# A change to a kernel

A Trainium2 kernel in raw Bass for eight cores. Each change is traced through the code before it is run; then its result is given, and at the end why.

## The inputs

The reference program's inputs, by name, type and shape, before any split over the cores:

~~~text
x: float32 [2, 2048, 512]
ctx_768: float32 [2, 77, 384]
L0_xattn_norm_g: float32 [512]
L0_xattn_norm_b: float32 [512]
L0_xattn_tnorm_g: float32 [384]
L0_xattn_tnorm_b: float32 [384]
L0_xattn_Wq: float32 [512, 512]
L0_xattn_bq: float32 [512]
L0_xattn_Wk: float32 [384, 512]
L0_xattn_bk: float32 [512]
L0_xattn_Wv: float32 [384, 512]
L0_xattn_bv: float32 [512]
L0_ffn_U1: float32 [512, 128]
L0_ffn_V1: float32 [128, 2048]
L0_ffn_b1: float32 [2048]
L0_ffn_U2: float32 [2048, 128]
L0_ffn_V2: float32 [128, 512]
L0_ffn_b2: float32 [512]
~~~

## The kernel

This version passes the check below.

~~~python
from contextlib import ExitStack
import numpy as np
import concourse.bass as bass
from concourse import mybir
ALU = mybir.AluOpType
ACT = mybir.ActivationFunctionType
AX = mybir.AxisListType
F32 = mybir.dt.float32
F32R = mybir.dt.float32r
P = 128
CORES = 8
EPS = 1e-5
HEADS = 16
DMA = 16
VECS = (("ng", 4), ("nb", 4), ("tg", 3), ("tb", 3), ("bq", 4), ("bk", 4), ("b1", 16))
def xattn_ffn(nc, x, ctx, vecs, rows, Wq, Wk, Wv, U1, V1, U2, V2, out):
    TB, D = x.shape
    N, L = ctx.shape
    F = V1.shape[1]
    RANK = V2.shape[0]
    HD = D // HEADS
    DC, LC, FC, TT = D // P, L // P, F // P, TB // P
    J = P // HD
    G = HEADS // J
    TH = TB // 2
    FP = FC // 2
    SCALE = float(HD) ** -0.5
    RING = 3
    HOLD = 3
    assert TB == 512 and D == 512 and RANK == P and J == 4 and DC == G
    with ExitStack() as stack:
        def sb(name, shape, dt=F32):
            return stack.enter_context(nc.sbuf_tensor(name, shape, dt))
        def sem(name):
            return stack.enter_context(nc.semaphore(name))
        xs = sb("xs", [P, TT, D])
        xn = sb("xn", [P, TT, D])
        x1 = sb("x1", [P, TT, D])
        xt = sb("xt", [P, DC, TB])
        wq = sb("wq", [P, G, DC * P])
        wk = sb("wk", [P, LC, D])
        wv = sb("wv", [P, LC, D])
        u1 = sb("u1", [P, DC, RANK])
        u1_chunks = sb("u1_chunks", [P, RANK])
        v1 = sb("v1", [P, F])
        u2 = sb("u2", [P, FC, RANK])
        v2 = sb("v2", [P, D])
        qh = sb("qh", [P, G, TB], F32R)
        ql = sb("ql", [P, G, TB], F32R)
        kf = sb("kf", [P, G, N])
        kbd = sb("kbd", [P, G, J * N], F32R)
        kh = sb("kh", [P, G, N], F32R)
        kl = sb("kl", [P, G, N], F32R)
        c_raw = sb("c_raw", [N, L])
        c_nrm = sb("c_nrm", [N, L])
        c_t = sb("c_t", [P, LC, N])
        vs = sb("vs", [N, D])
        ones = sb("ones", [N, G, HD])
        w = sb("w", [N, 2, HEADS, TH])
        yt = sb("yt", [P, 2, G, TH])
        mid = sb("mid", [P, 2, TB], F32R)
        mid2 = sb("mid2", [P, TB])
        hs = sb("hs", [P, HOLD, 2, 2 * TH], F32R)
        v1s = sb("v1s", [P, 2, F], F32R)
        u2s = sb("u2s", [P, 2, FC, RANK], F32R)
        row_v = sb("row_v", [N, D])
        row_o = sb("row_o", [P, D])
        vec = sb("vec", [P, sum(n for _, n in VECS)])
        ident = sb("ident", [P, P])
        select_raw = sb("select_raw", [P, G])
        mhalf = sb("mhalf", [P, 2])
        inv_d = sb("inv_d", [P, 1])
        bks = sb("bks", [P, G])
        table = sb("table", [P, 1])
        mneg = sb("mneg", [P, TT, P])
        mneg_t = sb("mneg_t", [P, TB], F32R)
        select = sb("select", [P, G, N], F32R)
        rinv = sb("rinv", [P, TT, HEADS])
        cst = sb("cst", [N, 6]); cmv = sb("cmv", [N, 2]); cvar = sb("cvar", [N, 1]); crs = sb("crs", [N, 1])
        st1 = sb("st1", [P, TT, 6]); mv1 = sb("mv1", [P, TT, 2]); var1 = sb("var1", [P, TT]); rs1 = sb("rs1", [P, TT])
        st2 = sb("st2", [P, TT, 6]); mv2 = sb("mv2", [P, TT, 2]); var2 = sb("var2", [P, TT]); rs2 = sb("rs2", [P, TT])
        y = xn
        x1b = xn
        x1t = xt
        sums = wk[:, 0, :].rearrange("p (a t) -> p a t", a=2)
        p_sb, mid_f = wk[:, 1, :], wk[:, 2, :]
        h = wv[:, 0:2, :]
        xo = xs
        col, at = {}, 0
        for name, n in VECS:
            col[name] = vec[:, at:at + n]
            at += n
        quad = stack.enter_context(nc.psum_tensor("quad", [P, J, 512], F32))
        high = [stack.enter_context(nc.psum_tensor(f"bank{i}", [P, 512], F32))[:] for i in range(J, 8)]
        bank = [quad[:, i, :] for i in range(J)] + high
        ctx_bank, key_bank, val_bank, mean_bank = bank[5], bank[4], bank[6], bank[5]
        turn_bank = [bank[0:2], bank[4:6]]
        q_bank = [[bank[6], bank[7], bank[6], bank[7]], [bank[7]] * G]
        max_bank = bank[0:4]
        turned_max = bank[0]
        y_bank = [[bank[4], bank[5]], [bank[0], bank[1]]]
        sum_bank = [bank[6], bank[2]]
        yb_bank = [[bank[4], bank[5]], [bank[3], bank[0]]]
        back_bank = [[bank[6], bank[4]], [bank[1], bank[0]]]
        p_bank = [bank[5], bank[1]]
        rsb_bank = [bank[6], bank[3]]
        h_bank = [bank[4], bank[7], bank[5]]
        u2_bank = [bank[6], bank[2]]
        out_bank = [bank[3], bank[0], bank[1], bank[6]]
        ctx_in = sem("ctx_in"); vec_in = sem("vec_in"); rowv_in = sem("rowv_in"); rowo_in = sem("rowo_in")
        x_in = [sem(f"x_in{t}") for t in range(TT)]
        wq_in = [sem(f"wq_in{g}") for g in range(G)]
        wk_in = [sem(f"wk_in{c}") for c in range(LC)]
        wv_in = sem("wv_in"); u1_in = sem("u1_in"); v1_in = sem("v1_in"); u2_in = sem("u2_in"); v2_in = sem("v2_in")
        out_done = sem("out_done")
        consts = sem("consts"); ident_done = sem("ident_done"); zeroed = sem("zeroed"); ones_done = sem("ones_done")
        select_sum = sem("select_sum"); select_done = sem("select_done")
        ctx_step = sem("ctx_step"); ctx_rstd = sem("ctx_rstd"); ctx_norm = sem("ctx_norm")
        ct_full = sem("ct_full"); ct_done = sem("ct_done")
        st1_done = sem("st1_done"); mv1_done = sem("mv1_done"); ln1_var = sem("ln1_var"); ln1_rstd = sem("ln1_rstd")
        norm_done = sem("norm_done"); xt_full = sem("xt_full"); xt_act = sem("xt_act"); xt_dve = sem("xt_dve")
        k_full = sem("k_full"); bks_done = sem("bks_done"); kf_done = sem("kf_done")
        kh_done = sem("kh_done"); kbd_dve = sem("kbd_dve"); kbd_act = sem("kbd_act"); kl_done = sem("kl_done")
        v_full = sem("v_full"); v_done = sem("v_done")
        u1_sum = sem("u1_sum"); mean_full = sem("mean_full"); u1_done = sem("u1_done")
        q_full = sem("q_full"); q_hi = sem("q_hi"); q_lo = sem("q_lo")
        max_full = sem("max_full"); max_done = sem("max_done"); mt_full = sem("mt_full"); mt_done = sem("mt_done")
        sc_full = sem("sc_full"); exp_done = sem("exp_done")
        y_full = sem("y_full"); sum_full = sem("sum_full"); yt_done = sem("yt_done"); sums_done = sem("sums_done")
        sb_full = sem("sb_full"); yb_full = sem("yb_full"); rinv_done = sem("rinv_done"); div_done = sem("div_done")
        x1_done = sem("x1_done"); st2_done = sem("st2_done"); mv2_done = sem("mv2_done")
        ln2_var = sem("ln2_var"); ln2_rstd = sem("ln2_rstd"); rsb_full = sem("rsb_full")
        back_full = sem("back_full"); x1t_done = sem("x1t_done")
        p_full = sem("p_full"); p_copy = sem("p_copy"); mid_f_done = sem("mid_f_done"); mid_hi = sem("mid_hi")
        mid_done = sem("mid_done")
        v1_hi = sem("v1_hi"); v1_lo = sem("v1_lo"); u2_hi = sem("u2_hi"); u2_lo = sem("u2_lo")
        h_full = sem("h_full"); gelu_done = sem("gelu_done"); h_hi_act = sem("h_hi_act"); h_hi_dve = sem("h_hi_dve")
        h_lo = sem("h_lo"); h_used = sem("h_used")
        mid2_done = sem("mid2_done"); x1b_done = sem("x1b_done"); out_full = sem("out_full"); out_sum = sem("out_sum")
        def half_cols(half):
            return slice(TH * half, TH * (half + 1))
        def tile_cols(t):
            return slice(P * t, P * (t + 1))
        block = stack.enter_context(nc.Block())
        @block.sync
        def _(sp):
            sp.dma_start(c_raw[:], ctx).then_inc(ctx_in, DMA)
            for t in range(2):
                sp.dma_start(xs[:, t, :], x[P * t:P * (t + 1), :]).then_inc(x_in[t], DMA)
            sp.dma_start(vec[:], vecs).then_inc(vec_in, DMA)
            for c in range(LC):
                sp.dma_start(wk[:, c, :], Wk[:, c, :]).then_inc(wk_in[c], DMA)
            for g in range(G):
                sp.dma_start(wq[:, g, :], Wq[g]).then_inc(wq_in[g], DMA)
            for t in range(2, TT):
                sp.dma_start(xs[:, t, :], x[P * t:P * (t + 1), :]).then_inc(x_in[t], DMA)
            sp.dma_start(wv[:], Wv).then_inc(wv_in, DMA)
            sp.dma_start(row_v[:], rows[:, 0:D].to_broadcast([N, D])).then_inc(rowv_in, DMA)
            sp.dma_start(u1[:], U1).then_inc(u1_in, DMA)
            sp.dma_start(v1[:], V1).then_inc(v1_in, DMA)
            sp.dma_start(u2[:], U2).then_inc(u2_in, DMA)
            sp.dma_start(v2[:], V2).then_inc(v2_in, DMA)
            sp.dma_start(row_o[:], rows[:, D:2 * D].to_broadcast([P, D])).then_inc(rowo_in, DMA)
            for t in range(TT):
                sp.wait_ge(out_sum, t + 1)
                sp.dma_start(out[P * t:P * (t + 1), :], xo[:, t, :]).then_inc(out_done, DMA)
            sp.wait_ge(out_done, DMA * TT)
        @block.tensor
        def _(pe):
            def warm_up(n):
                for _ in range(n):
                    pe.matmul(key_bank[:, 0:P], ident[:], ident[:], start=True, stop=True)
            def turn(t):
                half, i = divmod(t, 2)
                pe.wait_ge(norm_done, t + 1)
                if t == 2:
                    pe.wait_ge(ct_done, LC)
                    pe.wait_ge(kf_done, 1)
                for c in range(DC):
                    o = turn_bank[half][c // 2]
                    at = TH * (c % 2) + P * i
                    mm = pe.transpose(o[:, at:at + P], xn[:, t, P * c:P * (c + 1)], ident[:])
                    if i == 1 and c % 2 == 1:
                        mm.then_inc(xt_full, 1)
            def keys(c):
                pe.wait_ge(wk_in[c], DMA)
                pe.wait_ge(ct_done, c + 1)
                for g in range(G):
                    mm = pe.matmul(key_bank[:, N * g:N * (g + 1)], wk[:, c, P * g:P * (g + 1)], c_t[:, c, :],
                                   start=(c == 0 and g == 0), stop=(c == LC - 1 and g == G - 1))
                if c == LC - 1:
                    mm.then_inc(k_full, 1)
            def values(c):
                if c == 0:
                    pe.wait_ge(wv_in, DMA)
                    pe.wait_ge(q_lo, G - 1)
                mm = pe.matmul(val_bank[0:N, :], c_t[:, c, :], wv[:, c, :], start=(c == 0), stop=(c == LC - 1))
                if c == LC - 1:
                    mm.then_inc(v_full, 1)
            def mean_u1():
                pe.wait_ge(u1_sum, 1)
                pe.wait_ge(xt_dve, 4)
                pe.matmul(mean_bank[:, 0:RANK], inv_d[:].to_broadcast([P, P]), u1_chunks[:], start=True,
                          stop=True).then_inc(mean_full, 1)
            def project_q(half, g):
                o = q_bank[half][g]
                n = G * half + g
                if half == 0:
                    pe.wait_ge(wq_in[g], DMA)
                if half == 0 and g >= 2:
                    pe.wait_ge(q_lo, n - 1)
                if half == 1:
                    pe.wait_ge(q_lo, n)
                for i, c in enumerate((0, 2, 1, 3)):
                    if g == 0:
                        pe.wait_ge(xt_dve if c >= 2 else xt_act, 2 * half + i // 2 + 1)
                    mm = pe.matmul(o[:, 0:TH], wq[:, g, P * c:P * (c + 1)], xt[:, c, half_cols(half)],
                                   start=(i == 0), stop=(i == DC - 1))
                mm.then_inc(q_full, 1)
            def max_pass(half, g):
                n = G * half + g
                pe.wait_ge(q_hi, n + 1)
                if n == 0:
                    pe.wait_ge(kbd_dve, 2)
                    pe.wait_ge(kbd_act, 2)
                if half == 1 and g == 0:
                    pe.wait_ge(exp_done, G)
                for k in range(2):
                    t, s = 2 * half + k, 2 * g + k
                    if s >= 4:
                        pe.wait_ge(max_done, 2 * G * half + s - 3)
                    pe.matmul(max_bank[s % 4][:, 0:J * N], qh[:, g, tile_cols(t)], kbd[:, g, :],
                              start=True, stop=True).then_inc(max_full, 1)
            def turn_max(half):
                pe.wait_ge(max_done, 2 * G * (half + 1))
                for k in range(2):
                    mm = pe.transpose(turned_max[:, P * k:P * (k + 1)], mneg[:, 2 * half + k, :], ident[:])
                mm.then_inc(mt_full, 1)
            def scores(half, pair):
                if half or pair:
                    pe.wait_ge(exp_done, G * half + 2 * pair)
                if pair == 0:
                    pe.wait_ge(mt_done, half + 1)
                    pe.wait_ge(q_lo, G * half + G)
                if half == 0 and pair == 0:
                    pe.wait_ge(select_done, 1)
                    pe.wait_ge(kl_done, 1)
                tokens = half_cols(half)
                for i in range(2):
                    g = 2 * pair + i
                    at = slice(TH * i, TH * (i + 1))
                    for j in range(J):
                        r = slice(HD * j, HD * (j + 1))
                        pe.matmul(quad[0:N, j, at], kbd[r, g, N * j:N * (j + 1)], qh[r, g, tokens], start=True, stop=False)
                    for j in range(J):
                        r = slice(HD * j, HD * (j + 1))
                        pe.matmul(quad[0:N, j, at], kl[r, g, :], qh[r, g, tokens], start=False, stop=False)
                    for j in range(J):
                        r = slice(HD * j, HD * (j + 1))
                        pe.matmul(quad[0:N, j, at], kbd[r, g, N * j:N * (j + 1)], ql[r, g, tokens], start=False, stop=False)
                    for j in range(J):
                        r = slice(HD * j, HD * (j + 1))
                        mm = pe.matmul(quad[0:N, j, at], select[r, g, :], mneg_t[r, tokens], start=False, stop=True)
                mm.then_inc(sc_full, 1)
            def weights_values(half, g):
                pe.wait_ge(exp_done, G * half + (g + 1 if half == 0 else G))
                if half == 0 and g == 0:
                    pe.wait_ge(v_done, 1)
                    pe.wait_ge(ones_done, G)
                    pe.wait_ge(u1_done, 1)
                at = slice(TH * (g % 2), TH * (g % 2 + 1))
                for j in range(J):
                    hd = J * g + j
                    mm = pe.matmul(y_bank[half][g // 2][HD * j:HD * (j + 1), at], vs[:, HD * hd:HD * (hd + 1)],
                                   w[:, half, hd, :], start=True, stop=True)
                if g % 2:
                    mm.then_inc(y_full, 1)
                for j in range(J):
                    hd = J * g + j
                    mm = pe.matmul(sum_bank[half][HD * j:HD * (j + 1), 0:TH], ones[:, g, :], w[:, half, hd, :],
                                   start=(g == 0), stop=(g == G - 1))
                if g == G - 1:
                    mm.then_inc(sum_full, 1)
            def turn_y(half):
                pe.wait_ge(sums_done, half + 1)
                for k in range(2):
                    mm = pe.transpose(sum_bank[half][:, P * k:P * (k + 1)], sums[:, half, P * k:P * (k + 1)], ident[:])
                mm.then_inc(sb_full, 1)
                pe.wait_ge(yt_done, 2 * half + 2)
                for k in range(2):
                    for g in range(G):
                        mm = pe.transpose(yb_bank[half][k][:, P * g:P * (g + 1)], yt[:, half, g, P * k:P * (k + 1)],
                                          ident[:])
                    mm.then_inc(yb_full, 1)
            def turn_back(t):
                half, k = divmod(t, 2)
                pe.wait_ge(x1_done, t + 1)
                if t == 0:
                    pe.wait_ge(rinv_done, 2)
                for c in range(DC):
                    mm = pe.transpose(back_bank[half][k][:, P * c:P * (c + 1)], x1[:, t, P * c:P * (c + 1)], ident[:])
                mm.then_inc(back_full, 1)
            def down1(half):
                pe.wait_ge(x1t_done, 2 * half + 2)
                if half == 0:
                    pe.wait_ge(u1_done, 1)
                for c in range(DC):
                    mm = pe.matmul(p_bank[half][:, 0:TH], u1[:, c, :], x1t[:, c, half_cols(half)],
                                   start=(c == 0), stop=(c == DC - 1))
                mm.then_inc(p_full, 1)
            def spread_rstd(half):
                pe.wait_ge(ln2_rstd, half + 1)
                for k in range(2):
                    t = 2 * half + k
                    mm = pe.matmul(rsb_bank[half][:, P * k:P * (k + 1)], rs2[:, t:t + 1].to_broadcast([P, P]), ident[:],
                                   start=True, stop=True)
                mm.then_inc(rsb_full, 1)
            def hidden(half, pair):
                n = FP * half + pair
                if pair == 0:
                    pe.wait_ge(mid_hi, half + 1)
                if n == 0:
                    pe.wait_ge(v1_lo, 4)
                if n == 1:
                    pe.wait_ge(q_lo, 2 * G)
                if n == 2:
                    pe.wait_ge(mid_done, 1)
                if n >= RING:
                    pe.wait_ge(gelu_done, 2 * (n + 1 - RING))
                for i in range(2):
                    cols = slice(P * (2 * pair + i), P * (2 * pair + i + 1))
                    o = h_bank[n % RING][:, TH * i:TH * (i + 1)]
                    pe.matmul(o, v1s[:, 0, cols], mid[:, 0, half_cols(half)], start=True, stop=False)
                    pe.matmul(o, v1s[:, 1, cols], mid[:, 0, half_cols(half)], start=False, stop=False)
                    if pair == 0:
                        pe.wait_ge(mid_done, half + 1)
                    mm = pe.matmul(o, v1s[:, 0, cols], mid[:, 1, half_cols(half)], start=False, stop=True)
                mm.then_inc(h_full, 1)
            def down2(half, pair):
                n = FP * half + pair
                if half == 0:
                    pe.wait_ge(h_hi_act, pair + 1)
                else:
                    pe.wait_ge(h_hi_dve, pair + 1)
                if n == 0:
                    pe.wait_ge(u2_lo, 4)
                o = u2_bank[half][:, 0:TH]
                for i in range(2):
                    f = 2 * pair + i
                    for part in range(2):
                        pe.matmul(o, u2s[:, part, f, :], hs[:, n % HOLD, 0, TH * i:TH * (i + 1)],
                                  start=(f == 0 and part == 0), stop=False)
                pe.wait_ge(h_lo, n + 1)
                for i in range(2):
                    f = 2 * pair + i
                    mm = pe.matmul(o, u2s[:, 0, f, :], hs[:, n % HOLD, 1, TH * i:TH * (i + 1)],
                                   start=False, stop=(f == FC - 1))
                mm.then_inc(h_used, 1)
            def up2(t):
                pe.wait_ge(mid2_done, t + 1)
                if t == 0:
                    pe.wait_ge(v2_in, DMA)
                    pe.wait_ge(mid_done, 2)
                if t == 3:
                    pe.wait_ge(mid2_done, 2)
                pe.matmul(out_bank[t][:], mid2[:, tile_cols(t)], v2[:], start=True, stop=True).then_inc(out_full, 1)
            pe.wait_ge(ident_done, 1)
            warm_up(9)
            pe.wait_ge(ctx_norm, 1)
            for c in range(LC):
                mm = pe.transpose(ctx_bank[:, N * c:N * (c + 1)], c_nrm[:, P * c:P * (c + 1)], ident[0:N, 0:N])
            mm.then_inc(ct_full, 1)
            warm_up(2)
            turn(0)
            keys(0)
            turn(1)
            keys(1)
            keys(2)
            project_q(0, 0)
            project_q(0, 1)
            max_pass(0, 0)
            project_q(0, 2)
            max_pass(0, 1)
            project_q(0, 3)
            max_pass(0, 2)
            turn(2)
            turn(3)
            max_pass(0, 3)
            values(0)
            values(1)
            turn_max(0)
            values(2)
            scores(0, 0)
            project_q(1, 0)
            scores(0, 1)
            mean_u1()
            project_q(1, 1)
            for g in range(G):
                weights_values(0, g)
            project_q(1, 2)
            max_pass(1, 0)
            turn_y(0)
            max_pass(1, 1)
            project_q(1, 3)
            turn_back(0)
            max_pass(1, 2)
            turn_back(1)
            max_pass(1, 3)
            down1(0)
            spread_rstd(0)
            turn_max(1)
            scores(1, 0)
            hidden(0, 0)
            scores(1, 1)
            hidden(0, 1)
            hidden(0, 2)
            for g in range(G):
                weights_values(1, g)
            down2(0, 0)
            hidden(0, 3)
            turn_y(1)
            for pair in range(1, FP):
                down2(0, pair)
                if pair + RING < FP:
                    hidden(0, pair + RING)
                if pair == 3:
                    turn_back(2)
                if pair == 4:
                    turn_back(3)
                if pair == 5:
                    down1(1)
                    spread_rstd(1)
            for pair in range(RING):
                hidden(1, pair)
            for pair in range(FP):
                down2(1, pair)
                if pair == 1:
                    up2(0)
                    up2(1)
                if pair + RING < FP:
                    hidden(1, pair + RING)
            up2(2)
            up2(3)
        @block.scalar
        def _(act):
            def turned(half):
                act.wait_ge(xt_full, 2 * half + 1)
                for c in range(2):
                    act.activation(xt[:, c, half_cols(half)], turn_bank[half][0][:, TH * c:TH * (c + 1)], ACT.Identity,
                                   bias=col["nb"][:, c:c + 1], scale=col["ng"][:, c:c + 1]).then_inc(xt_act, 1)
            def query(half, g):
                act.wait_ge(q_full, G * half + g + 1)
                act.activation(qh[:, g, half_cols(half)], q_bank[half][g][:, 0:TH], ACT.Identity,
                               bias=col["bq"][:, g:g + 1]).then_inc(q_hi, 1)
            def exponent(half, g):
                act.wait_ge(sc_full, 2 * half + g // 2 + 1)
                act.activation(w[:, half, J * g:J * (g + 1), :], quad[0:N, :, TH * (g % 2):TH * (g % 2 + 1)],
                               ACT.Exp).then_inc(exp_done, 1)
            def lift(half, i):
                act.wait_ge(y_full, 2 * half + i + 1)
                act.activation(yt[:, half, 2 * i:2 * i + 2, :], y_bank[half][i][:].rearrange("p (g t) -> p g t", g=2),
                               ACT.Copy).then_inc(yt_done, 1)
            def turned_back(t):
                half, k = divmod(t, 2)
                act.wait_ge(back_full, t + 1)
                act.activation(x1t[:, :, tile_cols(t)], back_bank[half][k][:].rearrange("p (c t) -> p c t", c=DC),
                               ACT.Copy).then_inc(x1t_done, 1)
            def copy_p(half):
                act.wait_ge(p_full, half + 1)
                act.activation(p_sb[:, half_cols(half)], p_bank[half][:, 0:TH], ACT.Copy).then_inc(p_copy, 1)
            def weight_hi(part):
                cols = slice(D * part, D * (part + 1))
                act.wait_ge(v1_in, DMA)
                act.activation(v1s[:, 0, cols], v1[:, cols], ACT.Copy).then_inc(v1_hi, 1)
            def weight2_hi(part):
                four = slice(4 * part, 4 * (part + 1))
                act.wait_ge(u2_in, DMA)
                act.activation(u2s[:, 0, four, :], u2[:, four, :], ACT.Copy).then_inc(u2_hi, 1)
            def gelu(half, pair):
                n = FP * half + pair
                act.wait_ge(h_full, n + 1)
                if n >= 2:
                    act.wait_ge(h_lo, n - 1)
                for i in range(2):
                    f = 2 * pair + i
                    act.activation(h[:, n % 2, TH * i:TH * (i + 1)], h_bank[n % RING][:, TH * i:TH * (i + 1)],
                                   ACT.Gelu_apprx_tanh, bias=col["b1"][:, f:f + 1]).then_inc(gelu_done, 1)
            def round_h(pair):
                act.wait_ge(gelu_done, 2 * pair + 2)
                if pair >= HOLD:
                    act.wait_ge(h_used, pair + 1 - HOLD)
                act.activation(hs[:, pair % HOLD, 0, :], h[:, pair % 2, :], ACT.Copy).then_inc(h_hi_act, 1)
            act.wait_ge(consts, 1)
            act.activation(table[:], mhalf[:, 0:1], ACT.Exp)
            act.wait_ge(vec_in, DMA)
            act.wait_ge(ct_full, 1)
            for c in range(LC):
                act.activation(c_t[:, c, :], ctx_bank[:, N * c:N * (c + 1)], ACT.Identity, bias=col["tb"][:, c:c + 1],
                               scale=col["tg"][:, c:c + 1]).then_inc(ct_done, 1)
            turned(0)
            act.wait_ge(kh_done, 1)
            act.wait_ge(zeroed, 1)
            for j in range(2, J):
                act.activation(kbd[HD * j:HD * (j + 1), :, N * j:N * (j + 1)], kh[HD * j:HD * (j + 1), :, :],
                               ACT.Copy).then_inc(kbd_act, 1)
            for g in range(G):
                query(0, g)
            turned(1)
            weight_hi(0)
            weight_hi(1)
            exponent(0, 0)
            exponent(0, 1)
            query(1, 0)
            weight_hi(2)
            exponent(0, 2)
            exponent(0, 3)
            weight_hi(3)
            query(1, 1)
            lift(0, 0)
            lift(0, 1)
            weight2_hi(0)
            weight2_hi(1)
            query(1, 2)
            weight2_hi(2)
            weight2_hi(3)
            query(1, 3)
            turned_back(0)
            turned_back(1)
            copy_p(0)
            for g in range(G):
                exponent(1, g)
            act.activation(table[:], mhalf[:, 0:1], ACT.Gelu_apprx_tanh)
            gelu(0, 0)
            round_h(0)
            lift(1, 0)
            gelu(0, 1)
            lift(1, 1)
            round_h(1)
            for pair in range(2, FP):
                gelu(0, pair)
                round_h(pair)
                if pair == 4:
                    turned_back(2)
                if pair == 5:
                    turned_back(3)
                if pair == 6:
                    copy_p(1)
            for pair in range(FP):
                gelu(1, pair)
        @block.vector
        def _(dve):
            def stats1(t):
                dve.wait_ge(x_in[t], DMA)
                dve.bn_stats(st1[:, t, :], xs[:, t, :]).then_inc(st1_done, 1)
            def variance1(half):
                two = slice(2 * half, 2 * half + 2)
                for t in (2 * half, 2 * half + 1):
                    dve.wait_ge(st1_done, t + 1)
                    dve.bn_aggr(mv1[:, t, :], st1[:, t, :]).then_inc(mv1_done, 1)
                dve.wait_ge(mv1_done, 2 * half + 2)
                dve.tensor_scalar(var1[:, two], mv1[:, two, 1], 1.0 + EPS, EPS * EPS, ALU.mult, ALU.add).then_inc(ln1_var, 1)
            def normalise(half):
                dve.wait_ge(ln1_rstd, half + 1)
                for t in (2 * half, 2 * half + 1):
                    dve.tensor_scalar(xn[:, t, :], xs[:, t, :], mv1[:, t, 0:1], rs1[:, t:t + 1], ALU.subtract,
                                      ALU.mult).then_inc(norm_done, 1)
            def turned(half):
                dve.wait_ge(xt_full, 2 * half + 2)
                for c in range(2, DC):
                    dve.tensor_scalar(xt[:, c, half_cols(half)], turn_bank[half][1][:, TH * (c - 2):TH * (c - 1)],
                                      col["ng"][:, c:c + 1], col["nb"][:, c:c + 1], ALU.mult, ALU.add).then_inc(xt_dve, 1)
            def query_lo(half, g):
                n = G * half + g
                dve.wait_ge(q_hi, n + 1)
                dve.scalar_tensor_tensor(out=ql[:, g, half_cols(half)], in0=q_bank[half][g][:, 0:TH],
                                         scalar=col["bq"][:, g:g + 1], in1=qh[:, g, half_cols(half)], op0=ALU.add,
                                         op1=ALU.subtract).then_inc(q_lo, 1)
            def reduce_max(half, g):
                for k in range(2):
                    t, s = 2 * half + k, 2 * g + k
                    dve.wait_ge(max_full, 2 * G * half + s + 1)
                    dve.tensor_reduce(mneg[:, t, g:g + HD * (J - 1) + 1:HD],
                                      max_bank[s % 4][:, 0:J * N].rearrange("p (j n) -> p j n", j=J), AX.X, ALU.max,
                                      negate=True).then_inc(max_done, 1)
            def turned_max_copy(half):
                dve.wait_ge(mt_full, half + 1)
                dve.tensor_copy(mneg_t[:, half_cols(half)], turned_max[:, 0:TH]).then_inc(mt_done, 1)
            def sums_copy(half):
                dve.wait_ge(sum_full, half + 1)
                dve.tensor_copy(sums[:, half, :], sum_bank[half][:, 0:TH]).then_inc(sums_done, 1)
            def invert(half):
                dve.wait_ge(sb_full, half + 1)
                for k in range(2):
                    dve.reciprocal(rinv[:, 2 * half + k, :].rearrange("p (g j) -> p g j", j=J),
                                   sum_bank[half][:, P * k:P * (k + 1)].rearrange("p (j i) -> p i j", j=J)[:, 0:G, :]).then_inc(rinv_done, 1)
            def divide(t):
                half, k = divmod(t, 2)
                dve.wait_ge(rinv_done, t + 1)
                dve.wait_ge(yb_full, t + 1)
                dve.tensor_tensor(y[:, t, :].rearrange("p (h d) -> p h d", d=HD),
                                  yb_bank[half][k][:].rearrange("p (h d) -> p h d", d=HD),
                                  rinv[:, t, :].unsqueeze(2).to_broadcast([P, HEADS, HD]), ALU.mult).then_inc(div_done, 1)
            def residual(t):
                dve.wait_ge(div_done, t + 1)
                dve.tensor_tensor(x1[:, t, :], xs[:, t, :], y[:, t, :], ALU.add).then_inc(x1_done, 1)
            def stats2(t):
                dve.wait_ge(x1_done, t + 1)
                dve.bn_stats(st2[:, t, :], x1[:, t, :]).then_inc(st2_done, 1)
            def variance2(half):
                two = slice(2 * half, 2 * half + 2)
                for t in (2 * half, 2 * half + 1):
                    dve.wait_ge(st2_done, t + 1)
                    dve.bn_aggr(mv2[:, t, :], st2[:, t, :]).then_inc(mv2_done, 1)
                dve.wait_ge(mv2_done, 2 * half + 2)
                dve.tensor_scalar(var2[:, two], mv2[:, two, 1], EPS, None, ALU.add).then_inc(ln2_var, 1)
            def middle(half):
                cols = half_cols(half)
                dve.wait_ge(p_copy, half + 1)
                dve.wait_ge(rsb_full, half + 1)
                dve.tensor_tensor(mid_f[:, cols], rsb_bank[half][:, 0:TH], p_sb[:, cols], ALU.mult).then_inc(mid_f_done, 1)
                dve.wait_ge(mid_f_done, half + 1)
                dve.tensor_copy(mid[:, 0, cols], mid_f[:, cols]).then_inc(mid_hi, 1)
                dve.wait_ge(mid_hi, half + 1)
                dve.tensor_tensor(mid[:, 1, cols], mid_f[:, cols], mid[:, 0, cols], ALU.subtract).then_inc(mid_done, 1)
            def split(half, pair):
                n = FP * half + pair
                if half == 0:
                    dve.wait_ge(h_hi_act, pair + 1)
                else:
                    dve.wait_ge(gelu_done, 2 * n + 2)
                    dve.wait_ge(h_used, n + 1 - HOLD)
                    dve.tensor_copy(hs[:, n % HOLD, 0, :], h[:, n % 2, :]).then_inc(h_hi_dve, 1)
                    dve.wait_ge(h_hi_dve, pair + 1)
                dve.tensor_tensor(hs[:, n % HOLD, 1, :], h[:, n % 2, :], hs[:, n % HOLD, 0, :],
                                  ALU.subtract).then_inc(h_lo, 1)
            def middle2(t):
                half = t // 2
                dve.wait_ge(h_used, FP * (half + 1))
                at = P * (t % 2)
                dve.tensor_copy(mid2[:, tile_cols(t)], u2_bank[half][:, at:at + P]).then_inc(mid2_done, 1)
            def result(t):
                dve.wait_ge(x1b_done, t + 1)
                dve.wait_ge(out_full, t + 1)
                dve.tensor_tensor(xo[:, t, :], out_bank[t][:], x1b[:, t, :], ALU.add).then_inc(out_sum, 1)
            dve.wait_ge(ident_done, 1)
            dve.tensor_reduce(select_raw[:], ident[:].rearrange("p (j i) -> p i j", j=J)[:, 0:G, :], AX.X,
                              ALU.add).then_inc(select_sum, 1)
            dve.wait_ge(ctx_in, DMA)
            dve.bn_stats(cst[:], c_raw[:]).then_inc(ctx_step, 1)
            stats1(0)
            dve.wait_ge(ctx_step, 1)
            dve.bn_aggr(cmv[:], cst[:]).then_inc(ctx_step, 1)
            dve.wait_ge(ctx_step, 2)
            dve.tensor_scalar(cvar[:], cmv[:, 1:2], EPS, None, ALU.add).then_inc(ctx_step, 1)
            stats1(1)
            variance1(0)
            dve.wait_ge(ctx_rstd, 1)
            dve.tensor_scalar(c_nrm[:], c_raw[:], cmv[:, 0:1], crs[:], ALU.subtract, ALU.mult).then_inc(ctx_norm, 1)
            normalise(0)
            dve.wait_ge(vec_in, DMA)
            dve.tensor_scalar(bks[:], col["bk"], SCALE, None, ALU.mult).then_inc(bks_done, 1)
            turned(0)
            dve.wait_ge(k_full, 1)
            dve.wait_ge(bks_done, 1)
            dve.scalar_tensor_tensor(out=kf[:], in0=key_bank[:, 0:G * N].rearrange("p (g n) -> p g n", g=G), scalar=SCALE,
                                     in1=bks[:].unsqueeze(2).to_broadcast([P, G, N]), op0=ALU.mult,
                                     op1=ALU.add).then_inc(kf_done, 1)
            dve.wait_ge(kf_done, 1)
            dve.tensor_copy(kh[:], kf[:]).then_inc(kh_done, 1)
            dve.wait_ge(kh_done, 1)
            dve.wait_ge(zeroed, 1)
            for j in range(2):
                dve.tensor_copy(kbd[HD * j:HD * (j + 1), :, N * j:N * (j + 1)],
                                kh[HD * j:HD * (j + 1), :, :]).then_inc(kbd_dve, 1)
            query_lo(0, 0)
            stats1(2)
            stats1(3)
            variance1(1)
            dve.wait_ge(zeroed, 2)
            reduce_max(0, 0)
            query_lo(0, 1)
            normalise(1)
            reduce_max(0, 1)
            query_lo(0, 2)
            reduce_max(0, 2)
            query_lo(0, 3)
            reduce_max(0, 3)
            turned_max_copy(0)
            turned(1)
            dve.wait_ge(u1_in, DMA)
            dve.tensor_reduce(u1_chunks[:], u1[:].rearrange("p c n -> p n c"), AX.X, ALU.add).then_inc(u1_sum, 1)
            dve.wait_ge(v_full, 1)
            dve.wait_ge(rowv_in, DMA)
            dve.tensor_tensor(vs[:], val_bank[0:N, :], row_v[:], ALU.add).then_inc(v_done, 1)
            dve.wait_ge(mean_full, 1)
            dve.tensor_tensor(u1[:], u1[:], mean_bank[:, 0:RANK].unsqueeze(1).to_broadcast([P, DC, RANK]),
                              ALU.subtract).then_inc(u1_done, 1)
            query_lo(1, 0)
            query_lo(1, 1)
            sums_copy(0)
            query_lo(1, 2)
            invert(0)
            divide(0)
            residual(0)
            divide(1)
            residual(1)
            reduce_max(1, 0)
            reduce_max(1, 1)
            stats2(0)
            stats2(1)
            variance2(0)
            query_lo(1, 3)
            reduce_max(1, 2)
            reduce_max(1, 3)
            turned_max_copy(1)
            middle(0)
            sums_copy(1)
            split(0, 0)
            invert(1)
            divide(2)
            residual(2)
            split(0, 1)
            divide(3)
            residual(3)
            split(0, 2)
            stats2(2)
            stats2(3)
            variance2(1)
            for pair in range(3, 6):
                split(0, pair)
            middle(1)
            split(0, 6)
            split(0, 7)
            split(1, 0)
            middle2(0)
            middle2(1)
            split(1, 1)
            split(1, 2)
            result(0)
            split(1, 3)
            result(1)
            for pair in range(4, FP):
                split(1, pair)
            middle2(2)
            middle2(3)
            result(2)
            result(3)
        @block.gpsimd
        def _(pool):
            pool.memset(mhalf[:], -0.5).then_inc(consts, 1)
            pool.memset(ident[:], 0.0).then_inc(consts, 1)
            pool.memset(inv_d[:], 1.0 / D)
            pool.wait_ge(consts, 2)
            pool.affine_select(out=ident[:], in_=ident[:], compare_op=ALU.not_equal, fill=1.0, base=0,
                               pattern=[[-1, P]], channel_multiplier=1).then_inc(ident_done, 1)
            pool.memset(kbd[:].bitcast(F32), 0.0).then_inc(zeroed, 1)
            pool.memset(mneg[:], 0.0).then_inc(zeroed, 1)
            pool.wait_ge(ctx_step, 3)
            pool.tensor_tensor(crs[:], cvar[:], mhalf[0:N, 0:1], ALU.pow).then_inc(ctx_rstd, 1)
            pool.wait_ge(ln1_var, 1)
            pool.tensor_tensor(rs1[:, 0:2], var1[:, 0:2], mhalf[:], ALU.pow).then_inc(ln1_rstd, 1)
            pool.memset(ones[:], 0.0).then_inc(zeroed, 1)
            pool.wait_ge(zeroed, 3)
            for g in range(G):
                pool.memset(ones[:, g, g:g + 1], 1.0).then_inc(ones_done, 1)
            pool.wait_ge(select_sum, 1)
            pool.tensor_copy(select[:], select_raw[:].unsqueeze(2).to_broadcast([P, G, N])).then_inc(select_done, 1)
            pool.wait_ge(kh_done, 1)
            pool.tensor_tensor(kl[:], kf[:], kh[:], ALU.subtract).then_inc(kl_done, 1)
            pool.wait_ge(ln1_var, 2)
            pool.tensor_tensor(rs1[:, 2:4], var1[:, 2:4], mhalf[:], ALU.pow).then_inc(ln1_rstd, 1)
            for part in range(4):
                cols = slice(D * part, D * (part + 1))
                pool.wait_ge(v1_hi, part + 1)
                pool.tensor_tensor(v1s[:, 1, cols], v1[:, cols], v1s[:, 0, cols], ALU.subtract).then_inc(v1_lo, 1)
            for part in range(4):
                four = slice(4 * part, 4 * (part + 1))
                pool.wait_ge(u2_hi, part + 1)
                pool.tensor_tensor(u2s[:, 1, four, :], u2[:, four, :], u2s[:, 0, four, :], ALU.subtract).then_inc(u2_lo, 1)
            pool.wait_ge(ln2_var, 1)
            pool.tensor_tensor(rs2[:, 0:2], var2[:, 0:2], mhalf[:], ALU.pow).then_inc(ln2_rstd, 1)
            pool.wait_ge(rowo_in, DMA)
            for half in range(2):
                if half:
                    pool.wait_ge(ln2_var, 2)
                    pool.tensor_tensor(rs2[:, 2:4], var2[:, 2:4], mhalf[:], ALU.pow).then_inc(ln2_rstd, 1)
                for t in (2 * half, 2 * half + 1):
                    pool.wait_ge(x1_done, t + 1)
                    pool.tensor_tensor(x1b[:, t, :], x1[:, t, :], row_o[:], ALU.add).then_inc(x1b_done, 1)
def build():
    nc = bass.Bass("TRN2", target_bir_lowering=False, num_devices=CORES)
    shapes = [("x", (512, 512)), ("ctx", (77, 384)), ("vecs", (P, sum(n for _, n in VECS))), ("rows", (1, 1024)),
              ("Wq", (4, P, 512)), ("Wk", (P, 3, 512)), ("Wv", (P, 3, 512)), ("U1", (P, 4, 128)), ("V1", (P, 2048)),
              ("U2", (P, 16, 128)), ("V2", (P, 512))]
    args = [nc.dram_tensor(f"in_{n}", s, F32, kind="ExternalInput").ap() for n, s in shapes]
    args.append(nc.dram_tensor("out", (512, 512), F32, kind="ExternalOutput").ap())
    xattn_ffn(nc, *args)
    return nc
def kernel(**inputs):
    from concourse.bass_utils import run_bass_kernel_spmd
    a = {n: np.asarray(v) for n, v in inputs.items()}
    att, ffn = "L0_xattn_", "L0_ffn_"
    x, ctx = a["x"], a["ctx_768"]
    B, T, D = x.shape
    per_batch = CORES // B
    TB = T // per_batch
    def chunked(w):
        return w.reshape(-1, P, w.shape[1]).transpose(1, 0, 2)
    vec_of = {"ng": att + "norm_g", "nb": att + "norm_b", "tg": att + "tnorm_g", "tb": att + "tnorm_b",
              "bq": att + "bq", "bk": att + "bk", "b1": ffn + "b1"}
    wq = chunked(a[att + "Wq"]).reshape(P, -1, D // P, P).transpose(2, 0, 1, 3).reshape(D // P, P, D)
    shared = {
        "vecs": np.concatenate([a[vec_of[n]].reshape(-1, P).T for n, _ in VECS], axis=1),
        "rows": np.concatenate([a[att + "bv"], a[ffn + "b2"]]).reshape(1, -1),
        "Wq": wq, "Wk": chunked(a[att + "Wk"]), "Wv": chunked(a[att + "Wv"]), "U1": chunked(a[ffn + "U1"]),
        "V1": a[ffn + "V1"], "U2": chunked(a[ffn + "U2"]), "V2": a[ffn + "V2"],
    }
    shared = {f"in_{n}": np.ascontiguousarray(v) for n, v in shared.items()}
    maps = []
    for c in range(CORES):
        b, i = divmod(c, per_batch)
        maps.append({"in_x": np.ascontiguousarray(x[b, TB * i:TB * (i + 1)]), "in_ctx": np.ascontiguousarray(ctx[b]), **shared})
    r = run_bass_kernel_spmd(build(), maps, core_ids=list(range(CORES)))
    return np.stack([r.results[c]["out"] for c in range(CORES)]).reshape(B, T, D)
~~~

## The check

Each version is built for the chip and then run in the instruction-level simulator with its race detector on. The run must end, and the outputs must be finite and agree with the reference within bounds. A version can fail by a data race, a semaphore race, a deadlock, NaN or inf, wrong values, a read of memory that it has not written, or a refusal by the build. The simulator fills memory that was never written with NaN and refuses most reads of bytes that still belong to an earlier tile.

## Change 1, to the kernel above

~~~diff
--- before.py
+++ after.py
@@ -95,7 +95,7 @@
         bank = [quad[:, i, :] for i in range(J)] + high
         ctx_bank, key_bank, val_bank, mean_bank = bank[5], bank[4], bank[6], bank[5]
         turn_bank = [bank[0:2], bank[4:6]]
-        q_bank = [[bank[6], bank[7], bank[6], bank[7]], [bank[7]] * G]
+        q_bank = [[bank[6], bank[7], bank[6], bank[7]], [bank[7], bank[6], bank[6], bank[7]]]
         max_bank = bank[0:4]
         turned_max = bank[0]
         y_bank = [[bank[4], bank[5]], [bank[0], bank[1]]]
@@ -210,7 +210,9 @@
                 if half == 0 and g >= 2:
                     pe.wait_ge(q_lo, n - 1)
                 if half == 1:
-                    pe.wait_ge(q_lo, n)
+                    pe.wait_ge(q_lo, G + (0, 0, 2, 1)[g])
+                if half == 1 and g == 1:
+                    pe.wait_ge(v_done, 1)
                 for i, c in enumerate((0, 2, 1, 3)):
                     if g == 0:
                         pe.wait_ge(xt_dve if c >= 2 else xt_act, 2 * half + i // 2 + 1)
@@ -268,6 +270,7 @@
                     pe.wait_ge(v_done, 1)
                     pe.wait_ge(ones_done, G)
                     pe.wait_ge(u1_done, 1)
+                    pe.wait_ge(q_lo, 2 * G - 1)
                 at = slice(TH * (g % 2), TH * (g % 2 + 1))
                 for j in range(J):
                     hd = J * g + j
@@ -395,31 +398,31 @@
             scores(0, 1)
             mean_u1()
             project_q(1, 1)
-            for g in range(G):
-                weights_values(0, g)
             project_q(1, 2)
             max_pass(1, 0)
-            turn_y(0)
             max_pass(1, 1)
             project_q(1, 3)
+            max_pass(1, 2)
+            weights_values(0, 0)
+            max_pass(1, 3)
+            weights_values(0, 1)
+            weights_values(0, 2)
+            weights_values(0, 3)
+            turn_max(1)
+            scores(1, 0)
+            turn_y(0)
+            scores(1, 1)
             turn_back(0)
-            max_pass(1, 2)
             turn_back(1)
-            max_pass(1, 3)
             down1(0)
             spread_rstd(0)
-            turn_max(1)
-            scores(1, 0)
+            for g in range(G):
+                weights_values(1, g)
             hidden(0, 0)
-            scores(1, 1)
             hidden(0, 1)
             hidden(0, 2)
-            for g in range(G):
-                weights_values(1, g)
-            down2(0, 0)
-            hidden(0, 3)
             turn_y(1)
-            for pair in range(1, FP):
+            for pair in range(FP):
                 down2(0, pair)
                 if pair + RING < FP:
                     hidden(0, pair + RING)
@@ -516,26 +519,27 @@
             exponent(0, 3)
             weight_hi(3)
             query(1, 1)
-            lift(0, 0)
-            lift(0, 1)
+            query(1, 2)
+            query(1, 3)
             weight2_hi(0)
             weight2_hi(1)
-            query(1, 2)
+            lift(0, 0)
             weight2_hi(2)
+            lift(0, 1)
             weight2_hi(3)
-            query(1, 3)
+            exponent(1, 0)
+            exponent(1, 1)
+            exponent(1, 2)
             turned_back(0)
+            exponent(1, 3)
             turned_back(1)
+            act.activation(table[:], mhalf[:, 0:1], ACT.Gelu_apprx_tanh)
             copy_p(0)
-            for g in range(G):
-                exponent(1, g)
-            act.activation(table[:], mhalf[:, 0:1], ACT.Gelu_apprx_tanh)
-            gelu(0, 0)
-            round_h(0)
             lift(1, 0)
-            gelu(0, 1)
             lift(1, 1)
-            round_h(1)
+            for pair in range(2):
+                gelu(0, pair)
+                round_h(pair)
             for pair in range(2, FP):
                 gelu(0, pair)
                 round_h(pair)
@@ -697,26 +701,26 @@
                               ALU.subtract).then_inc(u1_done, 1)
             query_lo(1, 0)
             query_lo(1, 1)
+            query_lo(1, 2)
+            reduce_max(1, 0)
+            reduce_max(1, 1)
+            query_lo(1, 3)
+            reduce_max(1, 2)
+            reduce_max(1, 3)
             sums_copy(0)
-            query_lo(1, 2)
+            turned_max_copy(1)
             invert(0)
             divide(0)
             residual(0)
             divide(1)
             residual(1)
-            reduce_max(1, 0)
-            reduce_max(1, 1)
             stats2(0)
             stats2(1)
             variance2(0)
-            query_lo(1, 3)
-            reduce_max(1, 2)
-            reduce_max(1, 3)
-            turned_max_copy(1)
+            sums_copy(1)
             middle(0)
-            sums_copy(1)
+            invert(1)
             split(0, 0)
-            invert(1)
             divide(2)
             residual(2)
             split(0, 1)
~~~

### Trace

1. The diff, in its order.
- `q_bank[1]` goes from bank 7 four times to banks 7, 6, 6, 7.
- `project_q`, half 1: the `q_lo` thresholds become 4, 4, 6, 5, and g=1 also waits `v_done` 1.
- `weights_values(0, 0)` gains a wait for `q_lo` 7.
- PE order: half 1's projections and max passes go ahead of or among `weights_values(0, *)`. `turn_max(1)` and `scores(1, 0)` come before `turn_y(0)`, and `scores(1, 1)` before `turn_back(0)`. `weights_values(1, *)` comes before all `hidden`, and the down2 loop starts at pair 0 after `turn_y(1)`.
- ACT order: queries (1,2) and (1,3) move early. The lifts sit among `weight2_hi`, the exponents (1,*) among the `turned_back` calls, and `lift(1, *)` before `gelu(0, 0)`.
- DVE order: query_lo(1,2), the max reductions and query_lo(1,3) come before `sums_copy(0)`. `sums_copy(1)` precedes `middle(0)`, and `invert(1)` precedes `split(0, 0)`.

2. Bank 7 in half 1. `project_q(1, 0)` waits `q_lo` 4, so the DVE read of q(0,3) is done; query_lo itself waited `q_hi` 4, so the ACT read is done too. `project_q(1, 3)` waits `q_lo` 5, which is query_lo(1,0), the last reader of bank 7. Queries (1,1) and (1,2) touch only bank 6. The bank's next user is `hidden(0, 1)`, which waits `q_lo` 8, so query_lo(1,3) has finished.

3. Bank 6 in half 1. Before g=1 the bank holds the value projection, read by `dve.tensor_tensor(vs[:], val_bank...)`. Can q(1,1) overwrite it? `pe.wait_ge(v_done, 1)` stands ahead of the matmul. For g=2 the wait is `q_lo` 6, which is query_lo(1,1). `weights_values(0, 0)` begins the sum group in bank 6 after `q_lo` 7, which is query_lo(1,2). Each query_lo follows its ACT query through `q_hi`, so neither engine still reads. The lowered threshold at g=1 protects nothing in bank 7, since g=1 no longer writes there.

4. Does `xt` still have its waits for g=1 to 3? The g=0 call waited `xt_act` 4 and `xt_dve` 4 earlier on the same PE queue. `turned_back(0)` overwrites `xt` columns 0 to 127 and `turned_back(1)` columns 128 to 255, while half 1 reads columns 256 to 511.

5. Max passes, half 1. g=0 waits `exp_done` 4, so banks 0 to 3 are free of exponent reads. s=0..3 use banks 0..3. s=4 and s=5 wait `max_done` 9 and 10; s=6 and s=7 wait 11 and 12. DVE supplies 9 to 12 in reduce_max(1,0) and (1,1), both ahead of query_lo(1,3). That needs query(1,3), hence `project_q(1, 3)`, which PE issues before `max_pass(1, 2)`. No cycle forms. `max_pass(1, 3)` runs inside the open sum group, but it writes banks 2 and 3, so the `has_written` bits of bank 6 stay. The Trainium skill's PSUM page limits a clear to the written bank and its quadrants.

6. Could `sums_copy(0)` before `turned_max_copy(1)` deadlock? `sums_copy(0)` needs `sum_full` 1 from `weights_values(0, 3)`, which precedes `turn_max(1)` on PE. That call waits `exp_done` 4, `v_done`, `u1_done`, `ones_done` 4 and `q_lo` 7. All are produced before DVE reaches `sums_copy(0)` or come from early ACT and Pool work. `scores(1, 0)` then waits `mt_done` 2, supplied next by DVE.

7. Scores, half 1, write all of banks 0 to 3. Before (1,0), `max_done` 16 and `mt_done` 2 cover every DVE reader, and `exp_done` 4 the ACT ones. Before (1,1), `exp_done` 6 is needed: exponents (1,0) and (1,1) follow `lift(0, 1)`, whose `y_full` 2 was given earlier. `turn_y(0)` between them waits `sums_done` 1 and `yt_done` 2, also available. It writes banks 6, 4 and 5, disjoint from the exponents' banks.

8. `turn_back(0)` writes bank 6 after `rinv_done` 2. `turn_back(1)` writes bank 4 after `x1_done` 2, so divide(0) has read it. ACT places exponent (1,3) between the two copies; its `sc_full` 4 precedes `turn_back(0)` on PE. `down1(0)` takes bank 5 after `x1t_done` 2; divide(1) finished by `x1_done` 2. `spread_rstd(0)` reuses bank 6, with its ACT reader covered by `x1t_done` 2. `ln2_rstd` 1 rests on variance2(0), ahead of `sums_copy(1)` on DVE, and on Pool work whose `v1_hi` and `u2_hi` inputs ACT issues before exponent (1,0).

9. `weights_values(1, *)` waits `exp_done` 8, freeing banks 0, 1 and 2. It precedes `hidden(0, 0)`, and that matters: `middle(0)` sits behind `sums_copy(1)`, which needs `sum_full` 2. PE issues the sums first, so `mid_hi` 1 can arrive. `copy_p(0)` needs only `p_full` 1. The h banks: bank 4's ACT read ended by `x1t_done` 2, bank 7 by `q_lo` 8, and bank 5's p copy by `mid_done` 1.

10. `turn_y(1)` waits `sums_done` 2 and `yt_done` 4. ACT lifts (1,0) and (1,1) before any gelu, from `y_full` 3 and 4. `invert(1)` ahead of `split(0, 0)` needs `sb_full` 2 from `turn_y(1)`, which PE issues ahead of `down2(0, 0)` and its `h_lo` 1. Banks 3 and 0 are free: exponents are done, and `yt_done` 4 covers bank 0's read.

11. Loop trips. Pair 0: `down2(0, 0)`, then `hidden(0, 3)` with `gelu_done` 2, once each as before. Bank 6's `rsb` read is over by `mid_done` 1. Pair 4: `hidden(0, 7)` waits `gelu_done` 10. Pair 7 issues no hidden. On ACT, gelu n=2 waits `h_lo` 1, and round_h(3) waits `h_used` 1; the pair range(2) then range(2, FP) covers each pair once. `turn_back(2)` and `(3)` use banks 1 and 0 after `yt_done` 4 and `x1_done` 4.

12. `sums`, `p_sb` and `mid_f` lie in separate `wk` chunks, `yt` and `w` are split by half, and no new operand type appears. Every threshold moved counts a single producing engine in its issue order. The riskiest new access is the q(1,1) write into bank 6 over the value projection, closed by `pe.wait_ge(v_done, 1)`; next is the sum group there, closed by `q_lo` 7. The forecast is that the version finishes with correct values.

Verdict before the run: it passes the check (chance of passing: 95 in 100).

### Result

The version passed the check. It also gave the right result on a Trainium2 chip.

## Why change 1 passed

A near version deadlocked:

~~~text
DeadlockException: Deadlock detected!
simulate(): machine quiescent with 5 timeline(s) still parked — deadlock:
  Core 0: DVE waits for PE, PE waits for DVE.
  Core 0: DVE is stuck at I-1086 (EventSemaphore, just before kernel.py:600): sb_full (Sem165) is 1 and must be >= 2. PE I-520 (Matmult, kernel.py:290) would add 1, but comes 12 instructions after I-508, where PE is stuck.
  Core 0: PE is stuck at I-508 (EventSemaphore, just before kernel.py:359): h_lo (Sem190) is 0 and must be >= 1. DVE I-1090 (TensorTensor, kernel.py:640) would add 1, but comes 4 instructions after I-1086, where DVE is stuck; 15 more instructions would add to it.
[cut]
~~~

From that version to this one:

~~~diff
--- before.py
+++ after.py
@@ -422,8 +422,6 @@
             hidden(0, 1)
             hidden(0, 2)
-            down2(0, 0)
-            hidden(0, 3)
             turn_y(1)
-            for pair in range(1, FP):
+            for pair in range(FP):
                 down2(0, pair)
                 if pair + RING < FP:
~~~

The place where this change could most easily break is a crossed order between PE and DVE. The change puts `invert(1)` before `split(0, 0)` on DVE. `invert(1)` waits `sb_full` 2, which comes from `turn_y(1)`. `down2(0, 0)` on PE waits `h_lo` 1, which comes from `split(0, 0)`. The order therefore holds only if PE issues `turn_y(1)` first, and here it does: `turn_y(1)` stands before `for pair in range(FP):`, whose first trip is `down2(0, 0)`. `turn_y(1)` needs `sums_done` 2, from `sums_copy(1)` ahead of `invert(1)`, and `yt_done` 4, from lifts that ACT issues before any gelu.

The near version kept `down2(0, 0)` and `hidden(0, 3)` ahead of `turn_y(1)`. Its message shows the cycle. DVE is stuck with `sb_full` at 1, and PE I-520, which would raise it, comes after I-508, where PE waits `h_lo` 1. DVE I-1090 would raise `h_lo`, but it comes after I-1086, where DVE is stuck.

The starting kernel had that same PE order. It was safe because `split(0, 0)` stood before `invert(1)` on DVE. The rule comes from the code and the message: each queue stops at its first unmet wait, so two engines must not each stop at a wait whose increment the other issues only later in its queue.

The trace in hindsight. The forecast was right. Step 10 decided it: it sets `invert(1)` and its `sb_full` 2 against `turn_y(1)`, issued before `down2(0, 0)` with its `h_lo` 1. The near version's run confirms that this cycle is real when the PE order is reversed.

One attribution in step 6 is false: "That call waits `exp_done` 4, `v_done`, `u1_done`, `ones_done` 4 and `q_lo` 7". `weights_values(0, 3)` waits only `exp_done` 4. The other four waits stand in `weights_values(0, 0)`, under `if half == 0 and g == 0:`, earlier on the same queue. The conclusion stands.

The result also bears out the bank 6 reuse traced in steps 3 and 8. No step rested on left-out lines.

To carry over. When a change swaps two waiting instructions on one engine's queue, find the producer of each wait and check that it does not itself stand behind a wait for something that this queue issues only later, including waits hidden inside helper calls such as `down2` and `turn_y`.
